# A change to a kernel

A Trainium2 kernel in Tile for eight cores. Each change is traced through the code before it is run; then its result is given, and at the end why.

## The inputs

From the reference program:

~~~python
kernel_name = 'mk_prb_d2_jaxref_r8_40acb0'
~~~

The reference program's inputs, by name, type and shape, before any split over the cores:

~~~text
L0_attn_x: bfloat16 [4, 512, 128]
L0_attn_W_disp: bfloat16 [128, 256]
L0_attn_W_val: bfloat16 [128, 128]
L0_attn_rel_pos_emb: bfloat16 [64, 16]
L0_attn_W_strain: bfloat16 [16, 16]
L0_attn_W_pos: bfloat16 [16, 16]
L0_attn_W_bond: bfloat16 [16, 1]
L0_attn_W_dmg: bfloat16 [16, 16]
L0_attn_b_dmg: bfloat16 [16]
L0_attn_W_dmg_out: bfloat16 [16, 1]
L0_attn_b_dmg_out: bfloat16 [1]
L0_attn_W_cproj: bfloat16 [128, 128]
L0_ffn_scale: bfloat16 [128]
L0_ffn_gate_w: bfloat16 [16, 128]
L0_ffn_gate_b: bfloat16 [16]
L0_ffn_mlp1_w: bfloat16 [16, 256, 128]
L0_ffn_mlp1_b: bfloat16 [16, 256]
L0_ffn_mlp2_w: bfloat16 [16, 128, 128]
L0_ffn_mlp2_b: bfloat16 [16, 128]
L1_attn_w_qkv: bfloat16 [128, 384]
L1_attn_w_out: bfloat16 [128, 128]
L1_ffn_rw1: bfloat16 [128, 512]
L1_ffn_rb1: bfloat16 [512]
L1_ffn_rw2: bfloat16 [512, 8]
L1_ffn_rb2: bfloat16 [8]
L1_ffn_W1: bfloat16 [8, 128, 512]
L1_ffn_b1: bfloat16 [8, 512]
L1_ffn_W2: bfloat16 [8, 512, 128]
L1_ffn_b2: bfloat16 [8, 128]
~~~

## The kernel

This version passes the check below. Parts that the changes do not touch are left out, as marked.

~~~python
from concourse import mybir
import concourse.bass as bass
from concourse.libnrt import PhysicalAddress, get_dma_mask_from_physical, logical_to_physical_core_id
AF = mybir.ActivationFunctionType
ALU = mybir.AluOpType
AX = mybir.AxisListType
ET = mybir.EngineType
BF = mybir.dt.bfloat16
F32 = mybir.dt.float32
I32 = mybir.dt.int32
PSUM = bass.MemoryType.PSUM
T = 512
W = 64
NH = 8
NEG = -1.0e30
EPS = 1e-5
DB = 16
VE = 72
SAFE_F2 = 32.0
def input_shard_spec():
    batch = ("core_a", "core_b")
    return {
        "L0_attn_x": (batch, None, None),
        "L0_attn_W_disp": (None, "hbm"),
        "L0_attn_W_val": (None, "hbm"),
        "L0_attn_W_cproj": ("hbm", None),
        "L0_ffn_mlp1_w": ("hbm", None, None),
        "L0_ffn_mlp1_b": ("hbm", None),
        "L0_ffn_mlp2_w": ("hbm", None, None),
        "L0_ffn_mlp2_b": ("hbm", None),
    }
def kernel(tc, ins, outs):
    nc = tc.nc
    with (
        tc.tile_pool(name="sb", bufs=1) as sb,
        tc.tile_pool(name="ps", bufs=1, space=PSUM) as ps,
    ):
        recv = [sb.tile([128, 2, 128] if g == 0 else [128, 1, 128], BF, name=f"recv{g}") for g in range(3)]
        gath = [sb.tile([128, 2, 4, 128], BF, name=f"gath{j}") for j in range(2)]
# ... lines 40 to 44 left out
def _peer(arm, rank):
    base = arm.logical - arm.logical % 8
    return PhysicalAddress.from_phys(logical_to_physical_core_id(base + rank, arm.node_id_4), node_id=arm.node_id_4)
def _send(cc, dst, src, sem, arm, rank):
    pa = _peer(arm, rank)
    mask = get_dma_mask_from_physical(arm.pa.phys, pa.phys)
    cc.remote_dma(dst, src, remote_sem=sem, pid=pa.pnc, routing_id=pa.rid, dma_engine_mask=mask)
    return bin(mask).count("1")
def _body(tc, nc, I, out, sb, ps, recv, gath, cc):
    half_v = nc.vector.partition_id() % 2
    half_s = nc.sync.partition_id() % 2
    valD = nc.dram_tensor("valD", [(W - 1) + T, VE], BF)
    rD = nc.dram_tensor("rD", [8, T], BF)
    x1D = nc.dram_tensor("x1D", [T, 128], F32)
    def t_(shape, dt, name, **kw):
        return sb.tile(shape, dt, name=name, **kw)
    def pm(dt=F32, n=512):
        return ps.tile([128, n], dt, name="pm", tag="pm", bufs=2)
    q0, q1 = nc.sync, nc.scalar
    x_sb = t_([128, 4, 128], BF, "x_sb")
    q0.dma_start(out=x_sb[:], in_=I("L0_attn_x")[0].rearrange("(k p) c -> p k c", p=128))
    wdisp = t_([128, 128], BF, "wdisp")
    q1.dma_start(out=wdisp[:], in_=I("L0_attn_W_disp")[:, :])
    wstr = t_([128, 16], BF, "wstr")
    q1.dma_start(out=wstr[:], in_=I("L0_attn_W_strain")[:, :].unsqueeze(0).to_broadcast([8, 16, 16]))
    wdmg = t_([128, 16], BF, "wdmg")
    q1.dma_start(out=wdmg[:], in_=I("L0_attn_W_dmg")[:, :].unsqueeze(0).to_broadcast([8, 16, 16]))
    vecs = t_([128, 3], BF, "vecs")
    q0.dma_start(out=vecs[:, 0:1], in_=I("L0_attn_W_bond")[:, :].unsqueeze(0).to_broadcast([8, 16, 1]))
    q0.dma_start(out=vecs[:, 1:2], in_=I("L0_attn_W_dmg_out")[:, :].unsqueeze(0).to_broadcast([8, 16, 1]))
    q0.dma_start(out=vecs[:, 2:3], in_=I("L0_attn_b_dmg")[:].unsqueeze(0).unsqueeze(2).to_broadcast([8, 16, 1]))
    wpos = t_([16, 8, 16], BF, "wpos")
    q0.dma_start(out=wpos[:], in_=I("L0_attn_W_pos")[:, :].unsqueeze(1).to_broadcast([16, 8, 16]))
    rel = t_([64, 16], BF, "rel")
    q0.dma_start(out=rel[:], in_=I("L0_attn_rel_pos_emb")[:, :])
    wval = t_([128, 64], BF, "wval")
    q0.dma_start(out=wval[:], in_=I("L0_attn_W_val")[:, :])
    bdo = t_([128, 1], BF, "bdo")
    q0.dma_start(out=bdo[:], in_=I("L0_attn_b_dmg_out")[:].unsqueeze(0).to_broadcast([128, 1]))
    gw = t_([16, 128], BF, "gw")
    q0.dma_start(out=gw[:], in_=I("L0_ffn_gate_w")[:, :])
    gb = t_([128, 16], BF, "gb")
    q0.dma_start(out=gb[:], in_=I("L0_ffn_gate_b")[:].unsqueeze(0).to_broadcast([128, 16]))
    fsc = t_([128, 1], BF, "fsc")
    q0.dma_start(out=fsc[:], in_=I("L0_ffn_scale")[:].unsqueeze(1))
    m1 = t_([128, 1024], BF, "m1")[:].rearrange("p (a b) -> p a b", a=8)
    q0.dma_start(out=m1, in_=I("L0_ffn_mlp1_w")[:, :, :].rearrange("e (i two) c -> i e two c", two=2)[:, :, 0, :])
    b1r = t_([8, 256], BF, "b1r")
    q0.dma_start(out=b1r[:], in_=I("L0_ffn_mlp1_b")[:, :])
    m2 = t_([128, 1024], BF, "m2")[:].rearrange("p (a b) -> p a b", a=8)
    q0.dma_start(out=m2, in_=I("L0_ffn_mlp2_w")[:, :, :].rearrange("e o i -> o e i"))
    b2r = t_([8, 128], BF, "b2r")
    q0.dma_start(out=b2r[:], in_=I("L0_ffn_mlp2_b")[:, :])
    wcp = t_([64, 128], BF, "wcp")
    q0.dma_start(out=wcp[:], in_=I("L0_attn_W_cproj")[:, :])
    wqkv = t_([128, 384], BF, "wqkv")
    q0.dma_start(out=wqkv[:], in_=I("L1_attn_w_qkv")[:, :])
    wout = t_([128, 128], BF, "wout")
    q0.dma_start(out=wout[:], in_=I("L1_attn_w_out")[:, :])
    rw1 = t_([128, 512], BF, "rw1")
    q0.dma_start(out=rw1[:], in_=I("L1_ffn_rw1")[:, :])
    rw2 = t_([128, 4, 8], BF, "rw2")
    q0.dma_start(out=rw2[:], in_=I("L1_ffn_rw2")[:, :].rearrange("(k p) e -> p k e", p=128))
    bias1 = t_([36, 128], BF, "bias1")
    q0.dma_start(out=bias1[0:32, :], in_=I("L1_ffn_b1")[:, :].rearrange("e (k f) -> (e k) f", f=128))
    q0.dma_start(out=bias1[32:36, :], in_=I("L1_ffn_rb1")[:].rearrange("(k f) -> k f", f=128))
    rb2 = t_([1, 8], BF, "rb2")
    q0.dma_start(out=rb2[:], in_=I("L1_ffn_rb2")[:].unsqueeze(0))
    fb1 = t_([8, 512], BF, "fb1")
    q0.dma_start(out=fb1[:], in_=I("L1_ffn_b1")[:, :])
    fb2 = t_([8, 128], BF, "fb2")
    q0.dma_start(out=fb2[:], in_=I("L1_ffn_b2")[:, :])
    ident = t_([128, 128], BF, "ident")
    mask8 = t_([128, 8], BF, "mask8")
    nhalf = t_([128, 4], F32, "nhalf")
    zer = t_([64, VE], BF, "zer")
    zrow = t_([1, 512], BF, "zrow")
    nident = t_([128, 128], BF, "nident")
    BDs = t_([128, 8, 16], BF, "BDs")
    BDd = t_([128, 8, 16], BF, "BDd")
    vec32 = t_([128, 3], F32, "vec32")
    wb = t_([128, 8], BF, "wb")
# ... lines 127 to 139 left out
    RT = t_([128, 64], F32, "RT")
# ... lines 141 to 143 left out
    with tc.manual_schedule(engines={ET.DVE, ET.Pool, ET.PE, ET.Activation}):
        nc.gpsimd.memset(ident[:], 1.0)
        nc.gpsimd.affine_select(out=ident[:], in_=ident[:], pattern=[[-1, 128]], compare_op=ALU.is_equal,
                                fill=0.0, base=0, channel_multiplier=1)
        nc.gpsimd.memset(mask8[:], 1.0)
        nc.gpsimd.affine_select(out=mask8[:], in_=mask8[:], pattern=[[-16, 8]], compare_op=ALU.is_ge,
                                fill=0.0, base=0, channel_multiplier=1)
        nc.gpsimd.affine_select(out=mask8[:], in_=mask8[:], pattern=[[16, 8]], compare_op=ALU.is_ge,
                                fill=0.0, base=15, channel_multiplier=-1)
        nc.vector.memset(nhalf[:], -0.5)
# ... lines 154 to 157 left out
        nc.vector.memset(Adb[:, 0:64], 0.0)
        nc.vector.tensor_scalar(nident[:], ident[:], -1.0, None, ALU.mult)
        pw = pm(BF, 128)
        nc.tensor.transpose(pw[:, 0:128], wdisp[:], ident[:])
        for k in range(4):
            nc.vector.bn_stats(st[:, k, :], x_sb[:, k, :])
# ... lines 164 to 184 left out
        pA = ps.tile([128, 2, T], F32, name="pA", tag="D", bufs=2)
# ... lines 186 to 204 left out
    q0.dma_start(out=valD[0:63, :], in_=zer[0:63, :])
    AR = t_([128, W, T], BF, "AR")
    def r_add(d):
        eng = nc.vector if d % 8 in (0, 3, 6) or d >= 60 else nc.gpsimd
        eng.tensor_scalar(AR[:, d, :], Ab[:, d + 1:d + 1 + T], RT[:, d:d + 1], 1.0, ALU.add, ALU.mult)
    def window(d, n_d, t, n_t):
        a = Adb[:]
        return bass.AP(tensor=a.tensor, offset=a.offset + t + 1 + d, ap=[list(a.ap[0]), [1, n_d], [1, n_t]])
    def stream(t0, nt, ds, nd, lb, ld, radd=False):
        half = nd // 2
        for d0 in ds:
# ... lines 216 to 218 left out
            G = g_[:].rearrange("p (d t) -> p d t", d=nd)
            for u in range(2):
                P_ = ps.tile([128, 1024], F32, name="P", tag="D", bufs=2)
                P = P_[:].rearrange("p (d t) -> p d t", d=half)
# ... lines 223 to 238 left out
            G = g_[:].rearrange("p (d t) -> p d t", d=nd)
# ... lines 240 to 250 left out
    last_gelu = [None]
    def seg_banks():
        return (ps.tile([128, 512], F32, name="lb", tag="lb"), ps.tile([128, 512], F32, name="ld", tag="ld"))
    def softhead(g, lb, ld, half=None, d0=0, d1=W):
        if g not in Dl:
            Dl[g] = t_([128, 1024], F32, "D", bufs=2)
        tz = t_([128, 512], F32, "tz", bufs=2)
        sl = slice(d0 * 8, d1 * 8)
        nc.scalar.activation(tz[:, sl], ld[:, sl], AF.Tanh, bias=hbo[:, 0:1], scale=0.5)
        if half is None:
            nc.vector.scalar_tensor_tensor(Dl[g][:, sl], tz[:, sl], -5.0, lb[:, sl], ALU.mult, ALU.add)
        else:
            o = Dl[g][:].rearrange("p (c x) -> p c x", c=2)[:, :, half * 256:(half + 1) * 256]
            nc.vector.scalar_tensor_tensor(o, tz[:].rearrange("p (c x) -> p c x", c=2), -5.0,
                                           lb[:].rearrange("p (c x) -> p c x", c=2), ALU.mult, ALU.add)
    mpart = {}
    def softmax_part(g, d0, d1):
        m = t_([128, 8], F32, f"mp{len(mpart)}")
        nc.vector.tensor_reduce(m[:], Dl[g][:, d0 * 8:d1 * 8].rearrange("p (d h) -> p h d", h=8), AX.X, ALU.max)
        mpart[len(mpart)] = m
    def soft_w(g):
        ks = ((0, 1), (2,), (3,))[g]
        n = len(ks)
        L = Dl[g][:, 0:512 * n].rearrange("p (c d h) -> p c d h", c=n, h=8)
# ... lines 275 to 286 left out
    def soft_pr(w3, k, q, nq):
        PR = t_([128, 32, VE], BF, "PR", bufs=2)
        for u in range(nq):
            n = 32 // nq
            us = slice(u * n, u * n + n)
            ds = slice(q * 32 + u * n, q * 32 + u * n + n)
            nc.vector.tensor_tensor(PR[:, us].rearrange("p d (e h) -> p d e h", e=9),
                                    vw[k][:, ds].rearrange("p d (e h) -> p d e h", e=9),
                                    w3[:, ds].unsqueeze(2).to_broadcast([128, n, 9, 8]), ALU.mult)
        return PR
    def soft_av(pav, PR, q, d0=0, d1=32):
        for d in range(d0, d1):
            nc.tensor.matmul(pav[:, 0:VE], ident[:], PR[:, d, :], start=(q == 0 and d == 0), stop=(q == 1 and d == 31))
    def soft_at(pav):
        ri = t_([128, 8], F32, "ri", bufs=2)
        nc.vector.reciprocal(ri[:], pav[:, 64:72])
        at = t_([128, 64], BF, "at0", bufs=2)
        nc.vector.tensor_tensor(at[:].rearrange("p (h e) -> p e h", h=8),
                                pav[:, 0:64].rearrange("p (e h) -> p e h", e=8),
                                ri[:].unsqueeze(1).to_broadcast([128, 8, 8]), ALU.mult)
        pat = pm(BF, 128)
        nc.tensor.transpose(pat[0:64, 0:128], at[:], ident[:])
        return pat
    def soft_atT(pat):
        atT = t_([64, 128], BF, "atT", bufs=2)
        nc.vector.tensor_copy(atT[:], pat[0:64, 0:128])
        pc = pm()
        nc.tensor.matmul(pc[:, 0:128], atT[:], wcp[:], start=True, stop=True)
        return pc
    def soft_part(pc, k):
        nc.vector.tensor_tensor(part[:, k, :], pc[:, 0:128], ffo[:, k, :], ALU.add)
        nc.gpsimd.tensor_tensor(xx[:, k, :], xx[:, k, :], part[:, k, :], ALU.add)
    def softrest(g):
        ks = ((0, 1), (2,), (3,))[g]
        for k, w3 in zip(ks, soft_w(g)):
            pav = pm()
            for q in range(2):
                soft_av(pav, soft_pr(w3, k, q, 2), q)
            soft_part(soft_atT(soft_at(pav)), k)
# ... lines 326 to 328 left out
    def pair_half(hf):
        lb, ld = seg_banks()
        b0 = (1 - hf) * 32
        def at_(bank):
            return lambda c, d: bank[:, c * 256 + (d - b0) * 8:c * 256 + (d - b0) * 8 + 8]
        stream(0, 256, (b0 + 24, b0 + 16, b0 + 8, b0), 8, at_(lb), at_(ld), radd=True)
        return lb, ld, 1 - hf
    def chunk_stream(k, ds, banks):
        lb, ld = banks
        stream(k * 128, 128, ds, 16, lambda c, d: lb[:, d * 8:d * 8 + 8], lambda c, d: ld[:, d * 8:d * 8 + 8])
# ... lines 339 to 346 left out
    q0.dma_start(out=valD[63:, :].rearrange("(k p) f -> p k f", p=128), in_=vsb[:])
# ... lines 348 to 351 left out
        q0.dma_start(out=v[:].rearrange("p a b -> p (a b)"), in_=src)
# ... lines 353 to 378 left out
    for k in range(4):
        nc.vector.max(mx[:, k, :], g[:, k, :])
    gm = t_([128, 4, 16], F32, "gm")
    nc.vector.tensor_tensor(gm[:], g[:], mx[:, :, 3:4].to_broadcast([128, 4, 16]), ALU.is_ge)
# ... lines 383 to 385 left out
    nc.scalar.activation(ge[:], gd[:], AF.Tanh, scale=-0.5)
    nc.vector.tensor_scalar(ge[:], ge[:], 1.0, None, ALU.add)
    gr = t_([128, 4, 16], F32, "gr")
    nc.vector.reciprocal(gr[:], ge[:])
    nc.vector.tensor_scalar(gr[:], gr[:], 2.0, -1.0, ALU.mult, ALU.add)
    nc.vector.tensor_tensor(gr[:], gr[:], gm[:], ALU.mult)
    gs = t_([128, 4], F32, "gs")
# ... lines 393 to 395 left out
    rt = t_([128, 4, 16], BF, "rt")
    nc.vector.tensor_tensor(rt[:], gr[:], gi[:].unsqueeze(2).to_broadcast([128, 4, 16]), ALU.mult)
    ro = t_([128, 4, 8], BF, "ro")
    nc.vector.tensor_copy(ro[:], rt[:, :, bass.ds(half_v * 8, 8)])
    prt = pm(BF, 512)
    for k in range(4):
        nc.tensor.transpose(prt[0:8, k * 128:(k + 1) * 128], ro[:, k, :], ident[:])
    rT = t_([8, T], BF, "rT")
    nc.vector.tensor_copy(rT[:], prt[0:8, :])
    q0.dma_start(out=rD[:, :], in_=rT[:])
    m1T = t_([128, 8, 128], BF, "m1T")
    m2T = t_([128, 8, 128], BF, "m2T")
    for src, dst, sc_ in ((m1, m1T, 1.0), (m2, m2T, 4.0)):
        for q in range(2):
            p_ = pm(BF, 512)
            for j in range(4):
                nc.tensor.transpose(p_[:, j * 128:(j + 1) * 128], src[:, q * 4 + j, :], ident[:])
            nc.vector.tensor_scalar(dst[:, q * 4:q * 4 + 4, :].rearrange("p a b -> p (a b)"), p_[:], sc_, None, ALU.mult)
    pb1 = pm(BF, 128)
    nc.tensor.transpose(pb1[:, 0:8], b1r[:].rearrange("e (i two) -> e two i", two=2)[:, 0, :], ident[0:8, 0:8])
    b1T = t_([128, 8], F32, "b1T")
    nc.vector.tensor_copy(b1T[:], pb1[:, 0:8])
    hrs, ths = [], []
    def ffn_half(q):
        rbc = t_([128, 4, T], BF, "rbc")
        q0.dma_start(out=rbc[:], in_=rD[q * 4:q * 4 + 4, :].unsqueeze(0).to_broadcast([128, 4, T]))
        hs = t_([128, 4, T], BF, "hs")
        for e in range(4):
            p_ = pm()
            nc.tensor.matmul(p_[:], m1T[:, q * 4 + e, :], tT[:], start=True, stop=True)
            nc.vector.tensor_scalar(hs[:, e, :], p_[:], b1T[:, q * 4 + e:q * 4 + e + 1], 7.0, ALU.add, ALU.min)
        hr_ = t_([128, 4, T], BF, "hrs", bufs=2)
        nc.vector.tensor_tensor(hr_[:], hs[:], rbc[:], ALU.mult)
        th = t_([128, 4, T], BF, "th", bufs=2)
        nc.scalar.activation(th[:], hs[:], AF.Tanh, scale=0.851)
        nc.vector.tensor_tensor(th[:], th[:], hr_[:], ALU.mult)
        hrs.append(hr_)
        ths.append(th)
    def ffn_y():
        acc = pm()
        nc.tensor.matmul(acc[:], zrow[:, 0:128], zrow[:], start=True, stop=False, skip_group_check=True)
        for k in range(4):
            sl = slice(k * 128, (k + 1) * 128)
            nc.tensor.matmul(acc[:, sl], rT[:, sl], b2r[:], start=False, stop=False, skip_group_check=True)
            for e in range(8):
                nc.tensor.matmul(acc[:, sl], hrs[e // 4][:, e % 4, sl], m2T[:, e, :], start=False, stop=False, skip_group_check=True)
                nc.tensor.matmul(acc[:, sl], ths[e // 4][:, e % 4, sl], m2T[:, e, :], start=False, stop=(e == 7 and k == 3), skip_group_check=True)
        nc.vector.tensor_copy(ffo[:], acc[:].rearrange("p (a b) -> p a b", a=4))
    ffn_half(0)
    softhead(0, *h0[:2], half=h0[2])
    def l1_consts():
        nc.gpsimd.memset(va[:, :, :, 8:9], 1.0)
        nc.gpsimd.memset(mask16[:], 1.0)
        nc.gpsimd.affine_select(out=mask16[:], in_=mask16[:], pattern=[[-8, 16]], compare_op=ALU.is_ge,
                                fill=0.0, base=0, channel_multiplier=1)
        nc.gpsimd.affine_select(out=mask16[:], in_=mask16[:], pattern=[[8, 16]], compare_op=ALU.is_ge,
                                fill=0.0, base=7, channel_multiplier=-1)
    mask16 = t_([128, 16], BF, "mask16")
    xo = t_([128, 256], BF, "xo")
    nbT = t_([128, 36], F32, "nbT")
    cE = t_([8, 2, 128], BF, "cE")
    cR = t_([1, 8], BF, "cR")
    one1 = t_([1, 128], BF, "one1")
    def moe_consts():
        pb = pm(BF, 128)
        nc.tensor.transpose(pb[:, 0:36], bias1[:], ident[0:36, 0:36])
        nc.vector.tensor_scalar(nbT[:], pb[:, 0:36], -1.0, None, ALU.mult)
        bsel = t_([128, 8, 4, 8], BF, "bsel")
        nc.gpsimd.memset(bsel[:], 0.0)
        bT = t_([128, 36], BF, "bT")
        nc.vector.tensor_copy(bT[:], pb[:, 0:36])
        for e in range(8):
            nc.gpsimd.tensor_copy(bsel[:, e, :, e], bT[:, e * 4:e * 4 + 4])
        pce = pm()
        for e in range(8):
            for f in range(4):
                nc.tensor.matmul(pce[:, 0:8], w2[e // 4][:, e % 4, f, :], bsel[:, e, f, :], start=(e == 0 and f == 0), stop=(e == 7 and f == 3))
        cET = t_([128, 16], BF, "cET")
        nc.vector.memset(cET[:], 0.0)
        nc.vector.tensor_copy(cET[:, 0:8], pce[:, 0:8])
        nc.vector.tensor_copy(cET[:, 8:16:2], pce[:, 0:8:2])
        for i in range(2):
            pct = pm(BF, 128)
            nc.tensor.transpose(pct[0:8, 0:128], cET[:, i * 8:i * 8 + 8], ident[:])
            nc.vector.tensor_tensor(cE[:, i, :], pct[0:8, 0:128], fb2[:], ALU.add)
        pcr = pm()
        for f in range(4):
            nc.tensor.matmul(pcr[0:1, 0:8], bT[:, 32 + f:33 + f], rw2[:, f, :], start=(f == 0), stop=(f == 3))
        nc.vector.tensor_tensor(cR[:], pcr[0:1, 0:8], rb2[:], ALU.add)
        nc.vector.memset(one1[:], 1.0)
    xT = {}
    def l1_x1(k):
        x1 = t_([128, 128], F32, "x1", bufs=2)
        nc.vector.tensor_tensor(x1[:], xx[:, k, :], recv[k // 2 + k // 3][:, k if k < 2 else 0, :], ALU.add)
        s_ = t_([128, 6], F32, "st1", bufs=2)
        m_ = t_([128, 2], F32, "mv1", bufs=2)
        nc.vector.bn_stats(s_[:], x1[:])
        nc.vector.bn_aggr(m_[:], s_[:])
        e_ = t_([128, 1], F32, "ep1", bufs=2)
        nc.vector.tensor_scalar(e_[:], m_[:, 1:2], EPS, None, ALU.add)
        r_ = t_([128, 1], F32, "rs1", bufs=2)
        nc.gpsimd.tensor_tensor(r_[:], e_[:], nhalf[:, 0:1], ALU.pow)
        q0.dma_start(out=x1D[k * 128:(k + 1) * 128, :], in_=x1[:])
        if k == 1:
            q0.dma_start(out=x1o[:, 0, :], in_=x1D[bass.ds(half_s * 128, 128), :])
        elif k > 1:
            q0.dma_start(out=x1o[(k - 2) * 64:(k - 1) * 64, 1, :],
                         in_=x1D[k * 128:(k + 1) * 128, :].rearrange("(p two) c -> two p c", two=2)[bass.ds(half_s, 1)])
        return x1, m_, r_
    def l1_xn(k, x1, m_, r_):
        x_ = t_([128, 128], BF, "xn1", bufs=2)
        nc.vector.tensor_scalar(x_[:], x1[:], m_[:, 0:1], r_[:], ALU.subtract, ALU.mult)
        pT = pm(BF, 128)
        nc.tensor.transpose(pT[:, 0:128], x_[:], ident[:])
        return pT
    def l1_xT(k, pT):
        if k == 0:
            xT[0] = t_([128, 2, 128], BF, "xT1", bufs=2)
        xt = xT[0][:, k, :] if k < 2 else t_([128, 2, 128], BF, "xT1", bufs=2)[:, 0, :]
        nc.vector.tensor_copy(xt, pT[:, 0:128])
        return xt
    def l1_k(k, xt):
        pk = pm()
        nc.tensor.matmul(pk[:, 0:128], wqkv[:, 128:256], xt, start=True, stop=True)
        nc.vector.tensor_copy(kT[:, k * 128:(k + 1) * 128], pk[:, 0:128])
    def l1_q(k, xt):
        n = 128 if k == 1 else 64
        o = 0 if k == 1 else k * 64
        own_x = (xT[0][:, bass.ds(half_v, 1), :] if k == 1 else
                 xt.rearrange("p (t two) -> p two t", two=2)[:, bass.ds(half_v, 1), :]).rearrange("p a c -> p (a c)")
        nc.vector.tensor_copy(xo[:, o:o + n], own_x)
        pq = pm()
        nc.tensor.matmul(pq[:, 0:n], wqkv[:, 0:128], xo[:, o:o + n], start=True, stop=True)
        qs = t_([128, 128], BF, "qs", bufs=2)
        nc.vector.tensor_copy(qs[:, 0:n], pq[:, 0:n])
        nc.gpsimd.tensor_tensor(qm["ABC"[k - 1]][:], qs[:, 0:n].unsqueeze(1).to_broadcast([128, 16, n]),
                                mask16[:].unsqueeze(2).to_broadcast([128, 16, n]), ALU.mult)
    def l1_v(k, xt):
        pv_ = pm()
        nc.tensor.matmul(pv_[:, 0:128], xt, wqkv[:, 256:384], start=True, stop=True)
        nc.vector.tensor_copy(va[:, k, :, 0:8], pv_[:, 0:128].rearrange("p (h d) -> p h d", h=16))
    def l1_in(k):
        xt = l1_xT(k, l1_xn(k, *l1_x1(k)))
        l1_k(k, xt)
        if k:
            l1_q(k, xt)
        l1_v(k, xt)
    N = {"A": 128, "B": 64, "C": 64}
    XS = {"A": slice(0, 128), "B": slice(128, 192), "C": slice(192, 256)}
    m2_ = t_([128, 4, 128], F32, "m2")
    res, x1o = m2_[:, 0:2, :], m2_[:, 2:4, :]
    gT = t_([8, 256], BF, "gT")
    gates = [t_([128, 8], F32, f"gate{j}") for j in range(2)]
    qm = {}
    def xs(tl):
        return xo[:, tl * 128:(tl + 1) * 128]
    def route_up(tl):
        ph = pm()
        for f in range(4):
            nc.tensor.matmul(ph[:, f * 128:(f + 1) * 128], rw1[:, f * 128:(f + 1) * 128], xs(tl), start=True, stop=True)
        hr = t_([128, 4, 128], BF, "he", bufs=4)
        nc.vector.tensor_tensor(hr[:], ph[:].rearrange("p (a b) -> p a b", a=4),
                                nbT[:, 32:36].unsqueeze(2).to_broadcast([128, 4, 128]), ALU.max)
        return hr
    def route_score(hr):
        psc = pm()
        nc.tensor.matmul(psc[:, 0:8], one1[:], cR[:], start=True, stop=False)
        for f in range(4):
            nc.tensor.matmul(psc[:, 0:8], hr[:, f, :], rw2[:, f, :], start=False, stop=(f == 3))
        sc = t_([128, 8], F32, "sc", bufs=2)
        mx_ = t_([128, 8], F32, "mx1", bufs=2)
        zc = t_([128, 8], F32, "zc", bufs=2)
        nc.vector.tensor_copy(sc[:], psc[:, 0:8])
        nc.vector.max(mx_[:], sc[:])
        nc.vector.tensor_scalar(zc[:], sc[:], mx_[:, 0:1], None, ALU.subtract)
        return sc, mx_, zc
    def route_exp(zc, tanh):
        ge_ = t_([128, 8], F32, "ge1", bufs=2)
        if tanh:
            nc.scalar.activation(ge_[:], zc[:], AF.Tanh, scale=-0.5)
            nc.vector.tensor_scalar(ge_[:], ge_[:], 1.0, None, ALU.add)
            nc.vector.reciprocal(ge_[:], ge_[:])
            nc.vector.tensor_scalar(ge_[:], ge_[:], 2.0, -1.0, ALU.mult, ALU.add)
        else:
            nc.scalar.activation(ge_[:], zc[:], AF.Exp)
        return ge_
    def route_gate(tl, sc, mx_, ge_):
        gk = t_([128, 8], F32, "gk", bufs=2)
        nc.vector.scalar_tensor_tensor(gk[:], sc[:], mx_[:, 1:2], ge_[:], ALU.is_ge, ALU.mult)
        gs_ = t_([128, 1], F32, "gs1", bufs=2)
        nc.vector.reduce_sum(gs_[:], gk[:], AX.X)
        nc.vector.reciprocal(gs_[:], gs_[:])
        nc.vector.tensor_scalar(gates[tl][:], gk[:], gs_[:], None, ALU.mult)
    def route_gT(tl):
        gbf = t_([128, 8], BF, "gbf", bufs=2)
        nc.vector.tensor_copy(gbf[:], gates[tl][:])
        pgT = pm(BF, 128)
        nc.tensor.transpose(pgT[0:8, 0:128], gbf[:], ident[:])
        nc.vector.tensor_copy(gT[:, tl * 128:(tl + 1) * 128], pgT[0:8, 0:128])
    def moe_up(tl, e, ph=None):
        act = tl == 1 and e % 2 == 1
        ph = ph or pm()
        for f in range(4):
            o = ph[:, f * 128:(f + 1) * 128]
            nc.tensor.matmul(o, w1[e // 4][:, e % 4, f * 128:(f + 1) * 128], xs(tl), start=True, stop=not act)
            if act:
                nc.tensor.matmul(o, fb1[:, f * 128:(f + 1) * 128], ident[0:8, e:e + 1].to_broadcast([8, 128]), start=False, stop=True)
        he = t_([128, 4, 128], BF, "he", bufs=4)
        if act:
            nc.scalar.activation(he[:], ph[:, 0:512].rearrange("p (a b) -> p a b", a=4), AF.Relu)
        else:
            nc.vector.tensor_tensor(he[:], ph[:, 0:512].rearrange("p (a b) -> p a b", a=4),
                                    nbT[:, e * 4:e * 4 + 4].unsqueeze(2).to_broadcast([128, 4, 128]), ALU.max)
        return he
    def moe_down(e, he, tail=True):
        py = ps.tile([128, 512], F32, name="py", tag="ld") if tail else pm()
        for f in range(4):
            nc.tensor.matmul(py[:, 0:128], he[:, f, :], w2[e // 4][:, e % 4, f, :], start=(f == 0), stop=(f == 3))
        return py
    def moe_gate(tl, e, py):
        nc.vector.scalar_tensor_tensor(res[:, tl, :], py[:, 0:128], gates[tl][:, e:e + 1],
                                       x1o[:, tl, :] if e == 0 else res[:, tl, :], ALU.mult, ALU.add)
    n_inc = [None]
    def exchange(g):
        k0 = (0, 2, 3)[g]
        src = part[:, k0:k0 + (2 if g == 0 else 1), :]
        for arm in tc.SwitchCoreId([ET.Pool], n=512):
            n_inc[0] = _send(cc, recv[g][:], src, cc.sems[g], arm, (arm.logical % 8) ^ 1)
        cc.wait_inc(cc.sems[g], n_inc[0], acquire=[recv[g][:]])
    flag = t_([1, 1], I32, "flag")
    def bound():
        bm = t_([128, 128], BF, "bm")
        nc.gpsimd.memset(bm[:], 1.0)
        nc.gpsimd.affine_select(out=bm[:].rearrange("p (a b) -> p a b", b=8), in_=bm[:].rearrange("p (a b) -> p a b", b=8),
                                pattern=[[-8, 16], [0, 8]], compare_op=ALU.is_ge, fill=0.0, base=0, channel_multiplier=1)
        nc.gpsimd.affine_select(out=bm[:].rearrange("p (a b) -> p a b", b=8), in_=bm[:].rearrange("p (a b) -> p a b", b=8),
                                pattern=[[8, 16], [0, 8]], compare_op=ALU.is_ge, fill=0.0, base=7, channel_multiplier=-1)
        pg_ = pm()
        nc.tensor.matmul(pg_[:, 0:128], wqkv[:, 0:128], wqkv[:, 0:128], start=True, stop=True)
        nc.tensor.matmul(pg_[:, 128:256], wqkv[:, 128:256], wqkv[:, 128:256], start=True, stop=True)
        gq_ = t_([128, 128], F32, "tn")
        nc.vector.tensor_tensor(gq_[:], pg_[:, 0:128], bm[:], ALU.mult)
        nc.vector.tensor_tensor(gq_[:], pg_[:, 128:256], gq_[:], ALU.mult)
        rsum = t_([128, 1], F32, "rsum")
        nc.vector.reduce_sum(rsum[:], gq_[:], AX.X)
        bm32 = t_([128, 128], F32, "bm32")
        nc.gpsimd.tensor_copy(bm32[:], bm[:])
        pF = pm()
        nc.tensor.matmul(pF[0:1, 0:128], rsum[:], bm32[:], start=True, stop=True)
        f2 = t_([1, 1], F32, "f2")
        nc.vector.tensor_reduce(f2[:], pF[0:1, 0:128], AX.X, ALU.max)
        fl = t_([1, 1], F32, "fl")
        nc.vector.tensor_scalar(fl[:], f2[:], SAFE_F2, None, ALU.is_lt)
        nc.vector.tensor_scalar(fl[:], fl[:], -1.0, 1.0, ALU.mult, ALU.add)
        nc.vector.tensor_copy(flag[:], fl[:])
    PT_ = []
    SC = 128.0 ** -0.5
    def s_tile():
        return ps.tile([128, 1024], F32, name="S", tag="D", bufs=2)
    def scores(kb, g, sub=None):
        n = N[g]
        nh = 1024 // n
        for h0_ in range(0, 16, nh):
            S = s_tile()
            for j in range(2):
                hs = slice(h0_ + j * nh // 2, h0_ + (j + 1) * nh // 2)
                o = S[:, j * 512:(j + 1) * 512]
                nc.tensor.matmul(o, kT[:, kb * 128:(kb + 1) * 128], qm[g][:, hs, :], start=True, stop=(sub is None))
                if sub is not None:
                    nc.tensor.matmul(o, sub[0], sub[1][:, hs, XS[g]], start=False, stop=True)
            nc.scalar.activation(PT_[0][:, h0_:h0_ + nh, kb, XS[g]], S[:].rearrange("p (h q) -> p h q", h=nh), AF.Exp, scale=SC)
    def zero_bank(t, n):
        nc.tensor.matmul(t[:, 0:n], zrow[:, 0:128], zrow[:, 0:n], start=True, stop=False, skip_group_check=True)
    def weighted(pO, tl, kbs):
        for kb in kbs:
            for h in range(16):
                nc.tensor.matmul(pO[:, tl * 256 + h * 9:tl * 256 + h * 9 + 9], PT_[0][:, h, kb, tl * 128:(tl + 1) * 128], va[:, kb, h, :],
                                 start=False, stop=False, skip_group_check=True)
    at = t_([128, 2, 128], BF, "at1")
    def normalise(tl, p):
        o = p[:, tl * 256:tl * 256 + 144].rearrange("p (h d) -> p h d", h=16)
        ri = t_([128, 16], F32, "ri1", bufs=2)
        nc.vector.reciprocal(ri[:], o[:, :, 8])
        nc.vector.tensor_tensor(at[:, tl, :].rearrange("p (h d) -> p h d", h=16), o[:, :, 0:8],
                                ri[:].unsqueeze(2).to_broadcast([128, 16, 8]), ALU.mult)
    def with_true_max(mexp):
        mq = t_([128, 3, 16], BF, "mq")
        mT = t_([16, 256], BF, "mT")
        for i, g in enumerate("ABC"):
            n = N[g]
            for hp in range(8):
                S = s_tile()
                for j in range(2):
                    nc.tensor.matmul(S[0:n, j * 512:(j + 1) * 512], qm[g][:, hp * 2 + j, :], kT[:], start=True, stop=True)
                nc.vector.tensor_reduce(mq[0:n, i, hp * 2:hp * 2 + 2], S[0:n].rearrange("p (j k) -> p j k", j=2), AX.X, ALU.max)
            p_ = pm(BF, 128)
            nc.tensor.transpose(p_[0:16, 0:n], mq[0:n, i, :], ident[0:n, 0:n])
            nc.vector.tensor_copy(mT[:, XS[g]], p_[0:16, 0:n])
        nc.vector.tensor_tensor(mexp, mT[:].unsqueeze(1).to_broadcast([16, 16, 256]),
                                nident[0:16, 0:16].unsqueeze(2).to_broadcast([16, 16, 256]), ALU.mult)
        one16 = t_([16, 128], BF, "one16")
        nc.vector.memset(one16[:], 1.0)
        for kb in range(4):
            for g in "ABC":
                scores(kb, g, (one16[:], mexp))
    own = t_([128, 2, 128], BF, "own")
    def final(tl):
        pf = pm()
        p_ = pm(BF, 128)
        nc.tensor.transpose(p_[:, 0:128], at[:, tl, :], ident[:])
        aT = t_([128, 128], BF, "aT", bufs=2)
        nc.vector.tensor_copy(aT[:], p_[:, 0:128])
        nc.tensor.matmul(pf[:, 0:128], gT[:, tl * 128:(tl + 1) * 128], cE[:, tl, :], start=True, stop=False)
        nc.tensor.matmul(pf[:, 0:128], aT[:], wout[:], start=False, stop=True)
        nc.vector.tensor_tensor(own[:, tl, :], pf[:, 0:128], res[:, tl, :], ALU.add)
    def gather(tl):
        for arm in tc.SwitchCoreId([ET.Pool], n=512):
            r = arm.logical % 8
            _send(cc, gath[tl][:, r % 2, r // 2, :], own[:, tl, :], cc.sems[3 + tl], arm, 0)
            if r == 0:
                tot = 0
                for q in range(8):
                    tot += bin(get_dma_mask_from_physical(_peer(arm, q).phys, arm.pa.phys)).count("1")
                cc.wait_inc(cc.sems[3 + tl], tot, acquire=[gath[tl][:]])
    def store(tl):
        for hf in range(2):
            eng = nc.sync if hf == 0 or tl == 0 else nc.scalar
            if tl == 0:
                dst = out[:, hf * 128:(hf + 1) * 128, :].rearrange("b p c -> p b c")
            else:
                dst = out[:, 256:512, :].rearrange("b (p two) c -> two p b c", two=2)[hf]
            eng.dma_start(out=dst, in_=gath[tl][:, hf])
    def units(kb, g):
        nh = 1024 // N[g]
        return [(kb, g, h0_) for h0_ in range(0, 16, nh)]
    def score_mm(u):
        kb, g, h0_ = u
        nh = 1024 // N[g]
        S = s_tile()
        for j in range(2):
            nc.tensor.matmul(S[:, j * 512:(j + 1) * 512], kT[:, kb * 128:(kb + 1) * 128],
                             qm[g][:, h0_ + j * nh // 2:h0_ + (j + 1) * nh // 2, :], start=True, stop=True)
        return S
    def score_exp(u, S):
        kb, g, h0_ = u
        nh = 1024 // N[g]
        nc.scalar.activation(PT_[0][:, h0_:h0_ + nh, kb, XS[g]], S[:].rearrange("p (h q) -> p h q", h=nh), AF.Exp, scale=SC)
    SQ = []
    def score_fill(us, n=2):
        while us and len(SQ) < n:
            u = us.pop(0)
            SQ.append((u, score_mm(u)))
    def score_go(us, k=1):
        for _ in range(k):
            if SQ:
                score_exp(*SQ.pop(0))
                score_fill(us)
    nc.gpsimd.tensor_tensor(xx[:], x_sb[:], xn[:], ALU.add)
    h1 = pair_half(1)
    ffn_half(1)
    softhead(0, *h1[:2], half=h1[2])
    b2 = seg_banks()
    chunk_stream(2, (48, 32), b2)
    ffn_y()
    va = t_([128, 4, 16, 9], BF, "va")
    kT = t_([128, T], BF, "m1")
    qm["A"] = t_([128, 16, 128], BF, "hs")
    w1, w2 = [], []
    for q in range(2):
        w1.append(t_([128, 4, 512], BF, "hrs", bufs=2))
        q0.dma_start(out=w1[q][:], in_=I("L1_ffn_W1")[q * 4:q * 4 + 4, :, :].rearrange("e c f -> c e f"))
        w2.append(t_([128, 4, 4, 128], BF, "th", bufs=2))
        q0.dma_start(out=w2[q][:], in_=I("L1_ffn_W2")[q * 4:q * 4 + 4, :, :].rearrange("e (k f) o -> f e k o", f=128))
    softrest(0)
    l1_consts()
    chunk_stream(2, (16, 0), b2)
    softhead(1, *b2)
    exchange(0)
    b3 = seg_banks()
    chunk_stream(3, (48,), b3)
    l1_in(0)
    l1_in(1)
    softrest(1)
    chunk_stream(3, (32,), b3)
    moe_consts()
    bound()
    exchange(1)
    ALL = {ET.DVE, ET.Pool, ET.PE, ET.Activation}
    chunk_stream(3, (16,), b3)
    softhead(2, *b3, d0=16)
    softmax_part(2, 16, W)
    sc, mx_, zc = route_score(route_up(0))
    route_gate(0, sc, mx_, route_exp(zc, True))
    for e in range(2):
        moe_gate(0, e, moe_down(e, moe_up(0, e), False))
    chunk_stream(3, (0,), b3)
    AR2 = t_([128, 32768], BF, "AR")
    PT_.append(AR2[:, 0:16384].rearrange("p (h k q) -> p h k q", h=16, k=4))
    for i, g_ in enumerate("BC"):
        qm[g_] = AR2[:, 16384 + i * 1024:16384 + (i + 1) * 1024].rearrange("p (h q) -> p h q", h=16)
    mexp = AR2[0:16, 20480:24576].rearrange("p (h q) -> p h q", h=16)
    us = units(0, "A") + units(1, "A")
    with tc.issue_after(last_gelu[0].ins), tc.manual_schedule(engines=ALL):
        softhead(2, *b3, d1=16)
        softmax_part(2, 0, 16)
        score_fill(us)
        (w3,) = soft_w(2)
        ln2 = l1_x1(2)
        score_go(us)
        pav = pm()
        PR = soft_pr(w3, 3, 0, 2)
        soft_av(pav, PR, 0, 0, 16)
        pT = l1_xn(2, *ln2)
        soft_av(pav, PR, 0, 16, 32)
        score_go(us)
        PR = soft_pr(w3, 3, 1, 2)
        soft_av(pav, PR, 1, 0, 16)
        xt = l1_xT(2, pT)
        soft_av(pav, PR, 1, 16, 32)
        l1_k(2, xt)
        us += units(2, "A")
        score_go(us)
        pat = soft_at(pav)
        l1_q(2, xt)
        pc = soft_atT(pat)
        l1_v(2, xt)
        soft_part(pc, 3)
        score_go(us)
        pO = ps.tile([128, 512], F32, name="pO", tag="lb")
        zero_bank(pO, 512)
        he = moe_up(0, 2)
    exchange(2)
    us += units(0, "B") + units(1, "B") + units(2, "B")
    with tc.manual_schedule(engines=ALL):
        fr = nc.values_load(flag[0:1, 0:1], min_val=0, max_val=1)
        py = moe_down(2, he)
        score_go(us)
        he = moe_up(0, 3)
        moe_gate(0, 2, py)
        ln3 = l1_x1(3)
        py = moe_down(3, he)
        score_go(us)
        he = moe_up(0, 4)
        pT = l1_xn(3, *ln3)
        moe_gate(0, 3, py)
        score_go(us)
        xt = l1_xT(3, pT)
        py = moe_down(4, he)
        l1_k(3, xt)
        us += units(3, "A") + units(3, "B")
        score_go(us)
        l1_q(3, xt)
        moe_gate(0, 4, py)
        he = moe_up(0, 5)
        l1_v(3, xt)
        score_go(us)
        hr = route_up(1)
        py = moe_down(5, he)
        sc, mx_, zc = route_score(hr)
        us += units(0, "C") + units(1, "C") + units(2, "C") + units(3, "C")
        he = moe_up(0, 6)
        ge_ = route_exp(zc, False)
        moe_gate(0, 5, py)
        score_go(us)
        py = moe_down(6, he)
        route_gate(1, sc, mx_, ge_)
        he = moe_up(0, 7)
        score_go(us)
        moe_gate(0, 6, py)
        route_gT(0)
        py = moe_down(7, he)
        route_gT(1)
        weighted(pO, 0, (0, 1))
        score_go(us)
        hes = [moe_up(1, 0)]
        moe_gate(0, 7, py)
        weighted(pO, 0, (2,))
        hes.append(moe_up(1, 1))
        score_go(us)
        py = moe_down(0, hes.pop(0))
        hes.append(moe_up(1, 2))
        moe_gate(1, 0, py)
        score_go(us)
        py = moe_down(1, hes.pop(0))
        hes.append(moe_up(1, 3))
        moe_gate(1, 1, py)
        while SQ:
            score_go(us)
    with tc.If(fr > 0):
        zero_bank(pO, 512)
        with_true_max(mexp)
        weighted(pO, 0, (0, 1, 2))
    with tc.manual_schedule(engines=ALL):
        weighted(pO, 0, (3,))
        normalise(0, pO)
        py = moe_down(2, hes.pop(0))
        hes.append(moe_up(1, 4))
        moe_gate(1, 2, py)
        final(0)
        py = moe_down(3, hes.pop(0))
        hes.append(moe_up(1, 5))
        moe_gate(1, 3, py)
        py = moe_down(4, hes.pop(0))
        weighted(pO, 1, (0, 1))
        hes.append(moe_up(1, 6))
        moe_gate(1, 4, py)
        py = moe_down(5, hes.pop(0))
        weighted(pO, 1, (2, 3))
        hes.append(moe_up(1, 7))
        moe_gate(1, 5, py)
        normalise(1, pO)
        py = moe_down(6, hes.pop(0))
        moe_gate(1, 6, py)
        py = moe_down(7, hes.pop(0))
        moe_gate(1, 7, py)
        final(1)
    gather(0)
    store(0)
    gather(1)
    store(1)
~~~

## The check

Each version is built for the chip and then run in the instruction-level simulator with its race detector on. The run must end, and the outputs must be finite and agree with the reference within bounds. A version can fail by a data race, a semaphore race, a deadlock, NaN or inf, wrong values, a read of memory that it has not written, or a refusal by the build. The simulator fills memory that was never written with NaN and refuses most reads of bytes that still belong to an earlier tile. Tile gives a tile its slot at its first write; tiles of one tag take their slots in the order in which the code first writes them, while other ready work may be reordered; a deadlock over slots is found when the kernel is built.

## Change 1, to the kernel above

~~~diff
--- before.py
+++ after.py
@@ -110,8 +110,6 @@
     q0.dma_start(out=bias1[32:36, :], in_=I("L1_ffn_rb1")[:].rearrange("(k f) -> k f", f=128))
     rb2 = t_([1, 8], BF, "rb2")
     q0.dma_start(out=rb2[:], in_=I("L1_ffn_rb2")[:].unsqueeze(0))
-    fb1 = t_([8, 512], BF, "fb1")
-    q0.dma_start(out=fb1[:], in_=I("L1_ffn_b1")[:, :])
     fb2 = t_([8, 128], BF, "fb2")
     q0.dma_start(out=fb2[:], in_=I("L1_ffn_b2")[:, :])
     ident = t_([128, 128], BF, "ident")
@@ -425,10 +423,10 @@
             nc.tensor.matmul(p_[:], m1T[:, q * 4 + e, :], tT[:], start=True, stop=True)
             nc.vector.tensor_scalar(hs[:, e, :], p_[:], b1T[:, q * 4 + e:q * 4 + e + 1], 7.0, ALU.add, ALU.min)
         hr_ = t_([128, 4, T], BF, "hrs", bufs=2)
-        nc.vector.tensor_tensor(hr_[:], hs[:], rbc[:], ALU.mult)
+        nc.gpsimd.tensor_tensor(hr_[:], hs[:], rbc[:], ALU.mult)
         th = t_([128, 4, T], BF, "th", bufs=2)
         nc.scalar.activation(th[:], hs[:], AF.Tanh, scale=0.851)
-        nc.vector.tensor_tensor(th[:], th[:], hr_[:], ALU.mult)
+        nc.gpsimd.tensor_tensor(th[:], th[:], hr_[:], ALU.mult)
         hrs.append(hr_)
         ths.append(th)
     def ffn_y():
@@ -453,36 +451,34 @@
     mask16 = t_([128, 16], BF, "mask16")
     xo = t_([128, 256], BF, "xo")
     nbT = t_([128, 36], F32, "nbT")
-    cE = t_([8, 2, 128], BF, "cE")
+    cE = t_([8, 128], BF, "cE")
     cR = t_([1, 8], BF, "cR")
     one1 = t_([1, 128], BF, "one1")
+    bT = t_([128, 36], BF, "bT")
+    bsel = t_([128, 8, 4, 8], BF, "bsel")
     def moe_consts():
         pb = pm(BF, 128)
         nc.tensor.transpose(pb[:, 0:36], bias1[:], ident[0:36, 0:36])
         nc.vector.tensor_scalar(nbT[:], pb[:, 0:36], -1.0, None, ALU.mult)
-        bsel = t_([128, 8, 4, 8], BF, "bsel")
         nc.gpsimd.memset(bsel[:], 0.0)
-        bT = t_([128, 36], BF, "bT")
         nc.vector.tensor_copy(bT[:], pb[:, 0:36])
         for e in range(8):
             nc.gpsimd.tensor_copy(bsel[:, e, :, e], bT[:, e * 4:e * 4 + 4])
-        pce = pm()
-        for e in range(8):
-            for f in range(4):
-                nc.tensor.matmul(pce[:, 0:8], w2[e // 4][:, e % 4, f, :], bsel[:, e, f, :], start=(e == 0 and f == 0), stop=(e == 7 and f == 3))
-        cET = t_([128, 16], BF, "cET")
-        nc.vector.memset(cET[:], 0.0)
-        nc.vector.tensor_copy(cET[:, 0:8], pce[:, 0:8])
-        nc.vector.tensor_copy(cET[:, 8:16:2], pce[:, 0:8:2])
-        for i in range(2):
-            pct = pm(BF, 128)
-            nc.tensor.transpose(pct[0:8, 0:128], cET[:, i * 8:i * 8 + 8], ident[:])
-            nc.vector.tensor_tensor(cE[:, i, :], pct[0:8, 0:128], fb2[:], ALU.add)
         pcr = pm()
         for f in range(4):
             nc.tensor.matmul(pcr[0:1, 0:8], bT[:, 32 + f:33 + f], rw2[:, f, :], start=(f == 0), stop=(f == 3))
         nc.vector.tensor_tensor(cR[:], pcr[0:1, 0:8], rb2[:], ALU.add)
         nc.vector.memset(one1[:], 1.0)
+    def moe_bias():
+        pce = pm()
+        for e in range(8):
+            for f in range(4):
+                nc.tensor.matmul(pce[:, 0:8], w2[e // 4][:, e % 4, f, :], bsel[:, e, f, :], start=(e == 0 and f == 0), stop=(e == 7 and f == 3))
+        cET = t_([128, 8], BF, "cET")
+        nc.vector.tensor_copy(cET[:], pce[:, 0:8])
+        pct = pm(BF, 128)
+        nc.tensor.transpose(pct[0:8, 0:128], cET[:], ident[:])
+        nc.vector.tensor_tensor(cE[:], pct[0:8, 0:128], fb2[:], ALU.add)
     xT = {}
     def l1_x1(k):
         x1 = t_([128, 128], F32, "x1", bufs=2)
@@ -592,20 +588,13 @@
         pgT = pm(BF, 128)
         nc.tensor.transpose(pgT[0:8, 0:128], gbf[:], ident[:])
         nc.vector.tensor_copy(gT[:, tl * 128:(tl + 1) * 128], pgT[0:8, 0:128])
-    def moe_up(tl, e, ph=None):
-        act = tl == 1 and e % 2 == 1
-        ph = ph or pm()
+    def moe_up(tl, e):
+        ph = pm()
         for f in range(4):
-            o = ph[:, f * 128:(f + 1) * 128]
-            nc.tensor.matmul(o, w1[e // 4][:, e % 4, f * 128:(f + 1) * 128], xs(tl), start=True, stop=not act)
-            if act:
-                nc.tensor.matmul(o, fb1[:, f * 128:(f + 1) * 128], ident[0:8, e:e + 1].to_broadcast([8, 128]), start=False, stop=True)
+            nc.tensor.matmul(ph[:, f * 128:(f + 1) * 128], w1[e // 4][:, e % 4, f * 128:(f + 1) * 128], xs(tl), start=True, stop=True)
         he = t_([128, 4, 128], BF, "he", bufs=4)
-        if act:
-            nc.scalar.activation(he[:], ph[:, 0:512].rearrange("p (a b) -> p a b", a=4), AF.Relu)
-        else:
-            nc.vector.tensor_tensor(he[:], ph[:, 0:512].rearrange("p (a b) -> p a b", a=4),
-                                    nbT[:, e * 4:e * 4 + 4].unsqueeze(2).to_broadcast([128, 4, 128]), ALU.max)
+        nc.vector.tensor_tensor(he[:], ph[:].rearrange("p (a b) -> p a b", a=4),
+                                nbT[:, e * 4:e * 4 + 4].unsqueeze(2).to_broadcast([128, 4, 128]), ALU.max)
         return he
     def moe_down(e, he, tail=True):
         py = ps.tile([128, 512], F32, name="py", tag="ld") if tail else pm()
@@ -705,7 +694,7 @@
         nc.tensor.transpose(p_[:, 0:128], at[:, tl, :], ident[:])
         aT = t_([128, 128], BF, "aT", bufs=2)
         nc.vector.tensor_copy(aT[:], p_[:, 0:128])
-        nc.tensor.matmul(pf[:, 0:128], gT[:, tl * 128:(tl + 1) * 128], cE[:, tl, :], start=True, stop=False)
+        nc.tensor.matmul(pf[:, 0:128], gT[:, tl * 128:(tl + 1) * 128], cE[:], start=True, stop=False)
         nc.tensor.matmul(pf[:, 0:128], aT[:], wout[:], start=False, stop=True)
         nc.vector.tensor_tensor(own[:, tl, :], pf[:, 0:128], res[:, tl, :], ALU.add)
     def gather(tl):
@@ -745,11 +734,16 @@
         while us and len(SQ) < n:
             u = us.pop(0)
             SQ.append((u, score_mm(u)))
-    def score_go(us, k=1):
-        for _ in range(k):
-            if SQ:
-                score_exp(*SQ.pop(0))
-                score_fill(us)
+    def score_go(us):
+        score_fill(us)
+        if SQ:
+            score_exp(*SQ.pop(0))
+    HE, PY = {}, {}
+    def expert_step(j):
+        if j < 16:
+            HE[j] = moe_up(j // 8, j % 8)
+        if j - 1 in HE:
+            moe_gate((j - 1) // 8, (j - 1) % 8, moe_down((j - 1) % 8, HE.pop(j - 1)))
     nc.gpsimd.tensor_tensor(xx[:], x_sb[:], xn[:], ALU.add)
     h1 = pair_half(1)
     ffn_half(1)
@@ -768,7 +762,10 @@
         q0.dma_start(out=w2[q][:], in_=I("L1_ffn_W2")[q * 4:q * 4 + 4, :, :].rearrange("e (k f) o -> f e k o", f=128))
     softrest(0)
     l1_consts()
+    moe_consts()
+    bound()
     chunk_stream(2, (16, 0), b2)
+    moe_bias()
     softhead(1, *b2)
     exchange(0)
     b3 = seg_banks()
@@ -777,8 +774,6 @@
     l1_in(1)
     softrest(1)
     chunk_stream(3, (32,), b3)
-    moe_consts()
-    bound()
     exchange(1)
     ALL = {ET.DVE, ET.Pool, ET.PE, ET.Activation}
     chunk_stream(3, (16,), b3)
@@ -786,16 +781,17 @@
     softmax_part(2, 16, W)
     sc, mx_, zc = route_score(route_up(0))
     route_gate(0, sc, mx_, route_exp(zc, True))
-    for e in range(2):
+    NE = 2
+    for e in range(NE):
         moe_gate(0, e, moe_down(e, moe_up(0, e), False))
-    chunk_stream(3, (0,), b3)
-    AR2 = t_([128, 32768], BF, "AR")
-    PT_.append(AR2[:, 0:16384].rearrange("p (h k q) -> p h k q", h=16, k=4))
-    for i, g_ in enumerate("BC"):
-        qm[g_] = AR2[:, 16384 + i * 1024:16384 + (i + 1) * 1024].rearrange("p (h q) -> p h q", h=16)
-    mexp = AR2[0:16, 20480:24576].rearrange("p (h q) -> p h q", h=16)
-    us = units(0, "A") + units(1, "A")
-    with tc.issue_after(last_gelu[0].ins), tc.manual_schedule(engines=ALL):
+    with tc.manual_schedule(engines=ALL):
+        chunk_stream(3, (0,), b3)
+        AR2 = t_([128, 32768], BF, "AR")
+        PT_.append(AR2[:, 0:16384].rearrange("p (h k q) -> p h k q", h=16, k=4))
+        for i, g_ in enumerate("BC"):
+            qm[g_] = AR2[:, 16384 + i * 1024:16384 + (i + 1) * 1024].rearrange("p (h q) -> p h q", h=16)
+        mexp = AR2[0:16, 20480:24576].rearrange("p (h q) -> p h q", h=16)
+        us = units(0, "A") + units(1, "A")
         softhead(2, *b3, d1=16)
         softmax_part(2, 0, 16)
         score_fill(us)
@@ -819,67 +815,50 @@
         l1_q(2, xt)
         pc = soft_atT(pat)
         l1_v(2, xt)
+        score_go(us)
         soft_part(pc, 3)
-        score_go(us)
         pO = ps.tile([128, 512], F32, name="pO", tag="lb")
         zero_bank(pO, 512)
-        he = moe_up(0, 2)
+        expert_step(NE)
     exchange(2)
     us += units(0, "B") + units(1, "B") + units(2, "B")
     with tc.manual_schedule(engines=ALL):
         fr = nc.values_load(flag[0:1, 0:1], min_val=0, max_val=1)
-        py = moe_down(2, he)
-        score_go(us)
-        he = moe_up(0, 3)
-        moe_gate(0, 2, py)
+        score_go(us)
+        expert_step(NE + 1)
         ln3 = l1_x1(3)
-        py = moe_down(3, he)
-        score_go(us)
-        he = moe_up(0, 4)
+        score_go(us)
+        expert_step(NE + 2)
         pT = l1_xn(3, *ln3)
-        moe_gate(0, 3, py)
         score_go(us)
         xt = l1_xT(3, pT)
-        py = moe_down(4, he)
         l1_k(3, xt)
         us += units(3, "A") + units(3, "B")
-        score_go(us)
         l1_q(3, xt)
-        moe_gate(0, 4, py)
-        he = moe_up(0, 5)
+        score_go(us)
+        hr = route_up(1)
         l1_v(3, xt)
         score_go(us)
-        hr = route_up(1)
-        py = moe_down(5, he)
+        expert_step(NE + 3)
+        us += units(0, "C") + units(1, "C") + units(2, "C") + units(3, "C")
         sc, mx_, zc = route_score(hr)
-        us += units(0, "C") + units(1, "C") + units(2, "C") + units(3, "C")
-        he = moe_up(0, 6)
         ge_ = route_exp(zc, False)
-        moe_gate(0, 5, py)
-        score_go(us)
-        py = moe_down(6, he)
+        score_go(us)
+        weighted(pO, 0, (0, 1))
+        expert_step(NE + 4)
         route_gate(1, sc, mx_, ge_)
-        he = moe_up(0, 7)
-        score_go(us)
-        moe_gate(0, 6, py)
+        score_go(us)
+        weighted(pO, 0, (2,))
+        expert_step(NE + 5)
         route_gT(0)
-        py = moe_down(7, he)
+        score_go(us)
+        expert_step(NE + 6)
         route_gT(1)
-        weighted(pO, 0, (0, 1))
-        score_go(us)
-        hes = [moe_up(1, 0)]
-        moe_gate(0, 7, py)
-        weighted(pO, 0, (2,))
-        hes.append(moe_up(1, 1))
-        score_go(us)
-        py = moe_down(0, hes.pop(0))
-        hes.append(moe_up(1, 2))
-        moe_gate(1, 0, py)
-        score_go(us)
-        py = moe_down(1, hes.pop(0))
-        hes.append(moe_up(1, 3))
-        moe_gate(1, 1, py)
-        while SQ:
+        score_go(us)
+        j = NE + 7
+        while SQ or us:
+            expert_step(j)
+            j += 1
             score_go(us)
     with tc.If(fr > 0):
         zero_bank(pO, 512)
@@ -887,27 +866,24 @@
         weighted(pO, 0, (0, 1, 2))
     with tc.manual_schedule(engines=ALL):
         weighted(pO, 0, (3,))
+        expert_step(j)
         normalise(0, pO)
-        py = moe_down(2, hes.pop(0))
-        hes.append(moe_up(1, 4))
-        moe_gate(1, 2, py)
+        weighted(pO, 1, (0,))
+        expert_step(j + 1)
         final(0)
-        py = moe_down(3, hes.pop(0))
-        hes.append(moe_up(1, 5))
-        moe_gate(1, 3, py)
-        py = moe_down(4, hes.pop(0))
-        weighted(pO, 1, (0, 1))
-        hes.append(moe_up(1, 6))
-        moe_gate(1, 4, py)
-        py = moe_down(5, hes.pop(0))
-        weighted(pO, 1, (2, 3))
-        hes.append(moe_up(1, 7))
-        moe_gate(1, 5, py)
-        normalise(1, pO)
-        py = moe_down(6, hes.pop(0))
-        moe_gate(1, 6, py)
-        py = moe_down(7, hes.pop(0))
-        moe_gate(1, 7, py)
+        weighted(pO, 1, (1,))
+        j += 2
+        for kb in (2, 3):
+            expert_step(j)
+            weighted(pO, 1, (kb,))
+            j += 1
+        while j < 17:
+            expert_step(j)
+            if j == 15:
+                normalise(1, pO)
+            j += 1
+        if j > 17:
+            normalise(1, pO)
         final(1)
     gather(0)
     store(0)
~~~

### Trace

1. Hunks in order.
   - `fb1` and its load are removed.
   - Two `ffn_half` products move from DVE to Pool (tags `hrs`, `th`).
   - `cE` shrinks to `[8, 128]`. `bT` and `bsel` move out of `moe_consts`, and `moe_bias` is split off.
   - `moe_up` loses its Relu arm and its `ph` argument.
   - `final` reads `cE[:]`.
   - `score_go` fills before it pops. `expert_step`, `HE` and `PY` are new.
   - `moe_consts`, `bound` and `moe_bias` are called earlier.
   - `NE = 2`; `chunk_stream(3, (0,), b3)` and the `AR2` views enter the manual block, and `issue_after` goes.
   - The second manual block is rewritten around `expert_step`.
   - The last block uses a counter `j` to place `normalise(1, pO)`.

2. Pool products. `nc.gpsimd.tensor_tensor(hr_[:], hs[:], rbc[:], ALU.mult)` has three SBUF operands: `hs` and `rbc` are `t_` tiles in `sb`. The same holds for `th`. The Trainium skill's PSUM page forbids GpSimd only PSUM operands, so that rule refuses neither. The in-place `th` product follows the Tanh that writes `th`, and Tile supplies that wait across engines.

3. Bias arithmetic. Does dropping the Relu arm leave `cE` inconsistent? Every expert now computes max(x, -b), which equals relu(x + b) - b. The missing b goes through W2 into `pce`, and `cET[:]` now takes all eight columns for both token tiles. Formerly the second set kept only even experts, matching the Relu arm for odd ones. The algebra agrees for all 16 steps. No remaining printed line names `fb1`.

4. Moved constants. `moe_consts` writes `bsel`, `bT`, `nbT`, `cR` and `one1`. `moe_bias` reads `bsel` and `w2`; the `w2` loads stand above `softrest(0)`. `route_up(0)` reads `nbT` later. `bound` writes `flag` before `values_load`. Every reader follows its writer.

5. Stream in the manual block. `AR2` takes the slot of `AR` at its first write, after the last stream's reads in program order. The stream's body is partly left out. The printed part shows P tiles of tag "D" with two buffers, and nothing printed holds one across the later `s_tile` calls. `Dl[2]` was already created by `softhead(2, *b3, d0=16)`.

6. Units. For A, n = 128 gives nh = 8 and two units per key block, so 8 in all. For B and C, n = 64 gives nh = 16 and one unit each, so 4 and 4. The total is 16. Name them a0..a7, b0..b3, c0..c3.

7. First block. `score_fill(us)` makes SQ = [a0, a1].
   - Go 1 pops a0.
   - Go 2 fills a2 and pops a1.
   - Go 3, after `us += units(2, "A")`, fills a3 and pops a2.
   - Go 4, now ahead of `soft_part(pc, 3)`, fills a4 and pops a3.
   At most two S tiles are live, which fits "D" with bufs=2. `expert_step(2)` stores HE[2]; HE has no entry 1, so nothing goes down.

8. Second block, with `us` = [a5, b0, b1, b2].
   - Go 5 pops a4; step 3. Go 6 pops a5; step 4. Go 7 pops b0.
   - Then a6, a7 and b3 are appended. Go 8 pops b1, go 9 pops b2; step 5; c0..c3 are appended.
   - Go 10 pops a6; `weighted(pO, 0, (0, 1))` needs a0..a3, all popped.
   - Go 11 pops a7; `weighted(pO, 0, (2,))` needs a4 and a5, both popped.
   - Go 12 pops b3; step 8 is `moe_up(1, 0)`, whose `xs(1)` was filled by `l1_q(2)` and `l1_q(3)`. Go 13 pops c0.
   No go finds SQ empty, so 13 units are consumed and SQ = [c1], us = [c2, c3].

9. Tags on the way. Tag "he" has four buffers; at step 5 the live ones are HE[4], `hr` and HE[5], three in all. `py` (tag "ld", one buffer) is read by `moe_gate` before the next `moe_down`. `gates[1]` is written by `route_gate(1, sc, mx_, ge_)` before step 9 uses it. These places close.

10. The drain loop. `j = NE + 7` is 9.
    - Trip 1: step 9, j = 10, go 14 pops c1.
    - Trip 2: step 10, j = 11, go 15 fills c3 and pops c2.
    - Trip 3: step 11, j = 12, go 16 pops c3.
    SQ and us are empty, so j = 12 on leaving.

11. Last block with j = 12. Steps 12 and 13 run, and `normalise(0, pO)` runs between them. `j += 2` gives 14. The loop `for kb in (2, 3)` runs step 14 with kb 2 and step 15 with kb 3, leaving j = 16. All four key blocks are then in the tl = 1 half of `pO`.
    The loop `while j < 17` makes one trip with j = 16: `expert_step(16)` gates expert 15, `if j == 15:` is false, and j becomes 17. Then `if j > 17:` tests 17 > 17, which is false.
    Is `normalise(1, pO)` reached anywhere else? Its only two calls sit under those conditions. It is never emitted.

12. Consequence. `final(1)` issues `nc.tensor.transpose(p_[:, 0:128], at[:, tl, :], ident[:])` with tl = 1. The printed writers of `at` ("at1", `[128, 2, 128]`) are `normalise` calls only, and only tl = 0 ran. `soft_at` uses a different name, "at0". So `at[:, 1, :]` was never written, and by the check's rule it is filled with NaN. The transpose is a matmul against identity, `aT` copies NaN, and the `wout` matmul carries it into `own[:, 1, :]`, then through `gather(1)` to the output. The `tc.If` path cannot help: `with_true_max` does not write `at`.

13. Recheck of the count that decides. The miss needs j = 12 at the exit, hence 13 goes and 16 units. The 4 goes of the first block and 9 of the second are all in printed lines, and the unit counts follow from `N`. An exit at j = 11 would have met `j == 15`; 12 does not.

14. Weighing. No race, slot cycle or illegal operand was found in the printed lines. The skipped `normalise(1, pO)` is certain on every schedule, because it is Python control flow at build time. The cause is a read of unwritten bytes of `at`. No earlier tile is printed on those bytes, so the expected symptom is NaN at the transpose and in rows 256 to 511 of the output. The forecast is a failure by NaN, with a report as an unwritten read the nearest alternative.

Verdict before the run: it produces NaN or inf (chance of passing: 3 in 100).

### Result

The version produced NaN or inf.

~~~text
concourse.bass_interp.WorkerFailure: Worker process crashed during simulation: 1 (exit code 1), 2 (exit code 1), 3 (exit code 1), 4 (exit code 1), 5 (exit code 1), 6 (exit code 1), 7 (exit code 1), 8 (exit code 1)
Worker 1 raised bass_rust.NonfiniteError: pm_4250 has 16384 nan elements, 100%
(The other workers' errors are in this exception's `raised`, and on stderr.)
~~~

## Trying a fix

Steps 11 and 12 found it. The message's 16384 NaN elements, 100% of pm_4250, equal 128 × 128, the whole pm(BF, 128) output of the transpose in final(1). A repair must normalise half 1 whatever j is; directly after the kb loop suffices.

~~~diff
--- before.py
+++ after.py
@@ -878,11 +878,8 @@
             weighted(pO, 1, (kb,))
             j += 1
+        normalise(1, pO)
         while j < 17:
             expert_step(j)
-            if j == 15:
-                normalise(1, pO)
             j += 1
-        if j > 17:
-            normalise(1, pO)
         final(1)
     gather(0)
~~~

At the new call all four key blocks are in half 1 of pO, and all B and C units have been exponentiated. The call writes at[:, 1, :] once, before step 16 and final(1). Step 16 still gates expert 15. No tag is added, and the DVE work depends only on earlier matmuls. The crash may have hidden a later race or wrong values from the moved constants, but none is seen in the printed lines. Chance of passing: 90 in 100.

The patched version passed the check.

The run confirms that an unconditional `normalise(1, pO)` removes the NaN and that no second fault was hidden behind it in the simulator; the patched version was not run on a chip. The patch cures the fault and gives up no part of the change. For the printed counts the call stands between step 15 and step 16. Only an exit with a smaller `j` would place it ahead of more expert steps. No other printed place needs mending.

## Why change 1 failed

By the check's rule, memory that was never written holds NaN, so every slice of `at` that `final` reads needs its own `normalise` call first. Before the change, `normalise(1, pO)` stood unconditionally between `moe_gate(1, 5, py)` and `py = moe_down(6, hes.pop(0))`, so no counter could skip it.

On a chip the harm would be real (not run): attention for the second token tile would come from stale SBUF bytes, giving wrong rows 256 to 511.

The trace in hindsight. Step 11 decided it, resting on the counts in steps 6, 7, 8 and 10, and those counts hold on a recount. One sentence of step 13 is too narrow: the miss does not need `j` equal to 12, since an exit at 13 becomes 15 and then 17 and also skips both calls. The verdict stands. The result settles the doubt in step 14 between NaN and an unwritten read: the simulator reported NaN, very likely at the transpose tile. Step 12's later spread to `own[:, 1, :]` and the output was not reached by the failing run. Step 5 rested on left-out lines for `stream`; the patched version keeps that arrangement and passed.

To carry over. When calls are placed by a build-time counter, as with `j` here, run the counter to the exit of every loop and check that each required call is emitted, ahead of the code that reads its result, for the value that the counter really takes.
